# A change to a kernel

A Trainium2 kernel in Tile for eight cores. Each change is traced through the code before it is run; then its result is given, and at the end why.

## The inputs

From the reference program:

~~~python
kernel_name = 'mk_adaln_d1_jaxref_r8_78a280'
~~~

The reference program's inputs, by name, type and shape, before any split over the cores:

~~~text
L0_attn_x: bfloat16 [16, 256, 128]
L0_attn_time_decay: bfloat16 [1, 1, 128]
L0_attn_time_first: bfloat16 [1, 1, 128]
L0_attn_time_mix_k: bfloat16 [1, 1, 128]
L0_attn_time_mix_v: bfloat16 [1, 1, 128]
L0_attn_time_mix_r: bfloat16 [1, 1, 128]
L0_attn_Wk: bfloat16 [128, 128]
L0_attn_Wv: bfloat16 [128, 128]
L0_attn_Wr: bfloat16 [128, 128]
L0_attn_Wo: bfloat16 [128, 128]
L0_ffn_gate_w: bfloat16 [8, 128]
L0_ffn_w1: bfloat16 [8, 512, 128]
L0_ffn_w2: bfloat16 [8, 128, 512]
L0_ffn_w3: bfloat16 [8, 512, 128]
L0_c: bfloat16 [16, 128]
L0_wmod: bfloat16 [128, 768]
~~~

## The kernel

This version passes the check below.

~~~python
from contextlib import ExitStack
import concourse.bass as bass
from concourse.masks import make_identity
from concourse import mybir
F32 = mybir.dt.float32
BF16 = mybir.dt.bfloat16
F16 = mybir.dt.float16
U32 = mybir.dt.uint32
I32 = mybir.dt.int32
ALU = mybir.AluOpType
ACTF = mybir.ActivationFunctionType
AX = mybir.AxisListType
ET = mybir.EngineType
R8 = [list(range(8))]
EIGHT = ("core_a", "core_b", "hbm")
ORDER = """
dum st0 csx vf0 csa rsa0 csr rsb0 csm c2h xh0 c2l W1024 xt0 wt0 modm1 st1 modm2 wa0 vf1 wt1 wt2 wb0 gt0 vf2
wa1 mc0 moda gt1 modc rsa1 vf3 wb1 h0 g1 g2 vf4 mc4 gc0 rsb1 num wa2 W640 k0 xh1 wdx gs0 gc1 wdm wb2 g3 gs1
xt1 g4 sp0 wos gt2 v0 h1 dd0 gc2 ea10 k1 fa20 vcp0 fa10 gs2 ee10 ea20 fe20 r0 fe10 sp1 f2v0 ee20 sb0 nv0 v1
erA0 dd1 d1a0 sa0 erB0 r1 ea11 fa11 d1b0 vcp1 nu0 fe11 fa21 wot na0 ee11 d20 gwt fe21 rcA0 sb1 f2v1 erA1 rcB0
d1a1 ea21 yT0 sa1 woc ee21 nu1 W2944 wo0 erB1 d1b1 gwc x20 nv1 d21 s20 rcA1 rcB1 na1 r2a0 yT1 r2b0 tab xh20
W3328 wo1 x21 W512 xt20 s21 h20 h2f0 r2a1 W1152 A0 r2b1 A1 S0 gate0 xh21 S1 B0 A2 R0L M0 B1 S2 xt21 A3 R0ma
R0mb C1 R0Ln R0ia B2 R0D R0Z1 B3 h2f1 h21 A4 R0E S3 R0ib gate1 R0Z2 M2 R0X S4 A5 R1L R0T1 R0OH R1mb S5 R0T2
W384 A6 R1ib R1ma R0T3 R1Ln S6 A7 R1D R0E1 R1Z1 R1E R0E2 S7 R1Z2 W384 A8 R1ia R0sm M1 R1X S8 A9 R0rs R1T1 R1OH
R0OS R1T2 S9 W384 A10 R0wt M3 wb_mm1 S10 wtp0 R1T3 A11 wb_c1 R1E1 wr0 A12 R1E2 S11 wtd0 R1sm wb_mm0 X02 R1rs
S12 R1OS A13 X03 R1wt B4 wb_c0 wtp1 B5 M4 S13 B6 A14 C5 P0 A15 P1 B7 S14 D0 wr1 P2 S15 D1 wtd1 A16 P3 D2 M6
S16 D3 D4 M5 A17 A18 M7 S17 D5 D6 X04 S18 D7 A19 X05 A20 S19 B8 B9 X06 S20 M8 B10 A21 C9 X07 A22 M10 B11 S21
B12 M9 B13 C11 X100 M12 D8 X101 C13 D9 B14 M11 X102 S22 B15 M13 X103 D10 C14 M15 X104 B16 D11 X105 B17 M14
X106 D12 M16 X107 B18 D13 X110 M17 C18 D14 X111 B19 X112 D15 M18 B20 X113 M19 yb0 B21 X114 A23 C20 X115 ft0
D16 C21 X116 fo0 B22 D17 M20 X117 S23 A24 M21 bc0 B23 C22 D18 M23 S24 A25 B24 S25 D19 M22 A26 C24 B25 D20 S26
M24 A27 B26 C25 D21 A28 S27 M25 B27 out0 C26 D22 M27 A29 S28 B28 D23 M26 S29 D24 A30 C28 A31 B29 S30 M28 D25
S31 M29 B30 D26 yb10 B31 M30 D27 ft10 D28 M31 D29 D30 fo10 D31 bc10 yb11 ft11 fo11 bc11 out10 out11
"""
def input_shard_spec():
    return {
        "L0_attn_x": (EIGHT, None, None),
        "L0_c": (EIGHT, None),
        "L0_ffn_w1": (EIGHT, None, None),
        "L0_ffn_w2": (EIGHT, None, None),
        "L0_ffn_w3": (EIGHT, None, None),
    }
def kernel(tc, ins, outs):
    nc = tc.nc
    V, S, G, T, SP = nc.vector, nc.scalar, nc.gpsimd, nc.tensor, nc.sync
    x_in = ins["L0_attn_x"]
    out = outs[0]
    with (
        ExitStack() as wctx,
        tc.sbuf_pool(name="const", bufs=1) as cp,
        tc.sbuf_pool(name="wts", bufs=1) as wp,
        tc.sbuf_pool(name="att", bufs=2) as ap,
        tc.sbuf_pool(name="moe", bufs=14) as mp,
        tc.psum_pool(name="ps", bufs=2) as pp,
        tc.tile_pool(name="dram", bufs=1, space=bass.MemoryType.DRAM) as dp,
        tc.manual_schedule(engines={ET.PE, ET.Activation, ET.DVE, ET.Pool, ET.SP}),
    ):
        NB = {"A": 2, "K": 2, "R": 3, "Y": 1}
        def bank(tag, dt=F32, n=512):
            return pp.tile([128, n], dt, name="ps" + tag, tag=tag, bufs=NB[tag])
        S.preload_act_table_set("natural_log_exp_and_others")
        x = cp.tile([128, 2, 2, 128], BF16, name="x")
        wl = [wp.tile([128, 512], BF16, name=f"wl{m}") for m in range(3)]
        wq = [wp.tile([128, 128], BF16, name=f"wq{m}") for m in range(4)]
        wmod = wp.tile([128, 768], BF16, name="wmod")
        cT = cp.tile([128, 2], BF16, name="cT")
        vec = [cp.tile([128, 1], BF16, name=f"vec{i}") for i in range(5)]
        gw = wp.tile([8, 128], BF16, name="gw")
        VN = ("time_mix_k", "time_mix_v", "time_mix_r", "time_decay", "time_first")
        def ld_x(q, b):
            q.dma_start(out=x[:, b], in_=x_in[b].rearrange("(p j) c -> p j c", j=2))
        def ld_vec(q, i):
            q.dma_start(out=vec[i][:], in_=ins["L0_attn_" + VN[i]].rearrange("a b c -> c (a b)"))
        def ld_up(q, m, n):
            q.dma_start(out=wl[m][:].rearrange("p (j h) -> p j h", j=4), in_=ins[n][0].rearrange("(p j) h -> p j h", j=4))
        def ld_w(q, i):
            q.dma_start(out=wq[i][:], in_=ins["L0_attn_" + ("Wk", "Wv", "Wr", "Wo")[i]][:, :])
        warm = cp.tile([128, 512], BF16, name="warm")
        V.memset(warm[:], 0.0)
        identf = cp.tile([128, 128], F32, name="identf")
        make_identity(nc, identf[:])
        ident = cp.tile([128, 128], BF16, name="ident")
        V.tensor_copy(ident[:], identf[:])
        epst = cp.tile([128, 1], F32, name="epst")
        V.memset(epst[:], 1e-5)
        wall = [wp.tile([128, 8, 512], BF16, name=f"wall{m}") for m in range(3)]
        cw = wctx.enter_context(tc.collective(replica_groups=R8, shared_outs=[wa[:] for wa in wall], sems=3, stream="w"))
        ld_x(SP, 0)
        S.dma_start(out=cT[:], in_=ins["L0_c"].rearrange("b c -> c b"))
        ld_w(G, 1)
        ld_vec(SP, 0)
        S.dma_start(out=wmod[:], in_=ins["L0_wmod"][:, :])
        ld_w(G, 2)
        ld_up(SP, 0, "L0_ffn_w1")
        ld_w(S, 0)
        ld_x(SP, 1)
        ld_up(G, 1, "L0_ffn_w3")
        ld_vec(SP, 1)
        ld_vec(SP, 2)
        ld_vec(SP, 3)
        ld_vec(SP, 4)
        ld_w(SP, 3)
        SP.dma_start(out=gw[:], in_=ins["L0_ffn_gate_w"][:, :])
        SP.dma_start(out=wl[2][:], in_=ins["L0_ffn_w2"][0])
        nhalf = cp.tile([128, 1], F32, name="nhalf")
        V.memset(nhalf[:], -0.5)
        c38 = cp.tile([128, 1], F32, name="c38")
        V.memset(c38[:], 38.0)
        iotai = cp.tile([128, 8], U32, name="iotai")
        G.iota(iotai[:], pattern=[[1, 8]], base=0, channel_multiplier=0)
        st_ = [{n: ap.tile([128, 257], F32, name=n) for n in ("h", "pr", "sa", "sb")} for _ in range(2)]
        for s in st_:
            for n, v in (("h", 0.0), ("pr", -1e38), ("sa", 0.0), ("sb", 0.0)):
                V.memset(s[n][:, 0:1], v)
        wps = bank("Y")
        def dummy(n, cols=512):
            for _ in range(n):
                T.matmul(wps[:, 0:cols], lhsT=warm[:, 0:128], rhs=warm[:, 0:cols], start=True, stop=True)
        mod = cp.tile([128, 6, 2], F32, name="mod")
        vecf = cp.tile([128, 5], F32, name="vecf")
        wdec = cp.tile([128, 1], F32, name="wdec")
        nu = cp.tile([128, 1], F32, name="nu")
        wA = [wp.tile([128, 128], F32, name=f"wA{i}") for i in range(3)]
        wB = [wp.tile([128, 128], F32, name=f"wB{i}") for i in range(3)]
        def w_a(i):
            wqp = OPS["wqp"]
            S.activation(wA[i][:], wqp[:, i * 128 : (i + 1) * 128], ACTF.Copy, scale=vecf[:, i : i + 1])
        def w_b(i, act):
            wqp = OPS["wqp"]
            if act:
                S.activation(wB[i][:], wqp[:, i * 128 : (i + 1) * 128], ACTF.Copy, scale=om[:, i : i + 1])
                return
            V.tensor_sub(wB[i][:], wqp[:, i * 128 : (i + 1) * 128], wA[i][:])
        def to_f32(i):
            G.tensor_copy(vecf[:, i : i + 1], vec[i][:])
        def ln_stats(b, src):
            s = st_[b]
            st = ap.tile([128, 2, 6], F32, name="st")
            mv = ap.tile([128, 2, 2], F32, name="mv")
            for j in range(2):
                V.bn_stats(st[:, j], src[:, j])
            for j in range(2):
                V.bn_aggr(mv[:, j], st[:, j])
            s["mv"] = mv
        def ln_rs_a(b, pool_pow=False):
            s = st_[b]
            s["rs"] = rs = ap.tile([128, 2], F32, name="rs")
            if pool_pow:
                G.tensor_scalar_add(rs[:], s["mv"][:, :, 1], 1e-5)
            else:
                S.activation(rs[:], s["mv"][:, :, 1], ACTF.Ln, bias=epst[:])
        def ln_rs_b(b, pool_pow=False):
            rs = st_[b]["rs"]
            if pool_pow:
                G.tensor_tensor(rs[:], rs[:], nhalf[:].to_broadcast([128, 2]), ALU.pow)
            else:
                S.activation(rs[:], rs[:], ACTF.Exp, scale=-0.5)
        def ln_nm(b):
            s = st_[b]
            nm = ap.tile([128, 2], F32, name="nm")
            V.scalar_tensor_tensor(nm[:], s["mv"][:, :, 0], -1.0, s["rs"][:], ALU.mult, ALU.mult)
            s["nm"] = nm
        def ln_xh(b, src, act):
            s = st_[b]
            dst = ap.tile([128, 2, 128], F32, name="xh")
            for j in range(2):
                if act:
                    S.activation(dst[:, j], src[:, j], ACTF.Identity, bias=s["nm"][:, j : j + 1], scale=s["rs"][:, j : j + 1])
                else:
                    V.tensor_scalar(dst[:, j], src[:, j], s["mv"][:, j, 0:1], s["rs"][:, j : j + 1], ALU.subtract, ALU.mult)
            s["xh"] = dst
        def xh_t(b):
            s = st_[b]
            s["tp"] = bank("A")
            for j in range(2):
                T.transpose(s["tp"][:, j * 128 : (j + 1) * 128], s["xh"][:, j], identf[:])
        woT = wp.tile([128, 2, 128], F16, name="woT")
        gg = cp.tile([128, 2, 2], F32, name="gg")
        gwT = wp.tile([128, 8], F32, name="gwT")
        wog = cp.tile([128, 2, 128], F32, name="wog")
        def wo_scale():
            for b in range(2):
                S.activation(wog[:, b], wq[3][:], ACTF.Copy, scale=gg[:, 0, b : b + 1])
        wst, wpt = {}, {}
        def gather_t(m):
            pt = bank("R", BF16, 512)
            for j in range(4):
                src = wl[m][:, j * 128 : (j + 1) * 128] if m < 2 else wl[2][:].rearrange("p (q j) -> p j q", j=4)[:, j]
                T.transpose(pt[:, j * 128 : (j + 1) * 128], src, ident[:])
            wpt[m] = pt
        def gather_c(m, act):
            wst[m] = wp.tile([128, 512], BF16, name=f"wst{m}")
            if act:
                S.copy(wst[m][:], wpt[m][:])
            else:
                V.tensor_copy(wst[m][:], wpt[m][:])
        def gather_s(m):
            inc = cw.remote_dma_broadcast_einops(wall[m][:], wst[m][:], remote_sem=cw.sems[m], repeat="R p f -> S p R f")
            cw.wait_inc(cw.sems[m], inc, acquire=[wall[m][:]])
        x2 = cp.tile([128, 2, 2, 128], F32, name="x2")
        def h_(b):
            s = st_[b]
            S.activation(s["h"][:, 1:257].rearrange("c (p j) -> c j p", j=2), s["tp"][:, 0:256].rearrange("c (j p) -> c j p", j=2),
                         ACTF.Identity, bias=mod[:, 0, b : b + 1], scale=mod[:, 1, b : b + 1])
        def proj(b, i):
            s = st_[b]
            if i == 0:
                s["k"] = bank("K")[:, 0:256]
            elif i == 1:
                s["vr"] = bank("R")
            dst = s["k"] if i == 0 else s["vr"][:, (i - 1) * 256 : i * 256]
            T.matmul(dst, lhsT=wA[i][:], rhs=s["h"][:, 1:257], start=True, stop=False)
            T.matmul(dst, lhsT=wB[i][:], rhs=s["h"][:, 0:256], start=False, stop=True)
        def att(n, dt=F32):
            return ap.tile([128, 256], dt, name=n)
        def scan_p(b):
            s = st_[b]
            V.tensor_tensor_scan(s["pr"][:, 1:257], wdec[:].to_broadcast([128, 256]), s["k"], -1e38, ALU.add, ALU.max)
        def dd(b):
            s = st_[b]
            s["d"] = att("d")
            V.tensor_sub(s["d"][:], s["k"], s["pr"][:, 0:256])
        def v_copy(b):
            s = st_[b]
            s["v"] = att("v")
            S.copy(s["v"][:], s["vr"][:, 0:256])
        def scan_b(b):
            s = st_[b]
            V.tensor_tensor_scan(s["sb"][:, 1:257], s["f1"][:], s["f2"][:], 0.0, ALU.mult, ALU.add)
        def f2v_(b, eng):
            s = st_[b]
            s["f2v"] = att("f2v")
            eng.tensor_mul(s["f2v"][:], s["f2"][:], s["v"][:] if "v" in s else s["vr"][:, 0:256])
        def scan_a(b):
            s = st_[b]
            V.tensor_tensor_scan(s["sa"][:, 1:257], s["f1"][:], s["f2v"][:], 0.0, ALU.mult, ALU.add)
        def den2(b):
            s = st_[b]
            V.scalar_tensor_tensor(s["den"][:], s["er"][:], 1.0, s["den"][:], ALU.add, ALU.mult)
        def nv_(b, eng):
            s = st_[b]
            s["nv"] = att("nv")
            eng.tensor_mul(s["nv"][:], s["e2"][:], s["v"][:] if "v" in s else s["vr"][:, 0:256])
        def num_(b, eng):
            s = st_[b]
            s["num"] = att("num")
            eng.tensor_mul(s["num"][:], s["e1"][:], s["sa"][:, 0:256])
        def num_add(b, eng):
            s = st_[b]
            eng.tensor_add(s["num"][:], s["num"][:], s["nv"][:])
        def yT_(b, eng):
            s = st_[b]
            s["yT"] = att("yT", F16)
            eng.tensor_mul(s["yT"][:], s["num"][:], s["den"][:])
        def wo_mm(b):
            s = st_[b]
            s["po"] = bank("A")
            for j in range(2):
                T.matmul(s["po"][:, j * 128 : (j + 1) * 128], lhsT=s["yT"][:].rearrange("d (p j) -> d j p", j=2)[:, j], rhs=woT[:, b], start=True, stop=True)
        def x2_(b):
            V.tensor_add(x2[:, b], st_[b]["po"][:, 0:256].rearrange("p (j c) -> p j c", j=2), x[:, b])
        def gate(b):
            s = st_[b]
            lp = bank("A")
            for j in range(2):
                T.matmul(lp[:, j * 8 : (j + 1) * 8], lhsT=s["h2f"][:, j * 128 : (j + 1) * 128], rhs=gwT[:], start=True, stop=True)
            s["lp"] = lp
        def route_ops(b, exp):
            s = st_[b]
            sh = [128, 2, 2, 8]
            L, Ln, m8 = (ap.tile([128, 2, 8], F32, name=n) for n in ("L", "Ln", "m8"))
            i8 = ap.tile([128, 2, 8], U32, name="i8")
            D, Z, OH, E = (ap.tile(sh, F32, name=n) for n in ("D", "Z", "OH", "E"))
            sm = ap.tile([128, 2, 2], F32, name="sm")
            wt = ap.tile([128, 2, 8], BF16, name="wt")
            s["wt"] = wt
            Lb = L[:].unsqueeze(2).to_broadcast(sh)
            Mb = m8[:, :, 0:2].unsqueeze(3).to_broadcast(sh)
            return {
                "L": lambda: V.tensor_copy(L[:], s["lp"][:, 0:16].rearrange("p (j e) -> p j e", j=2)),
                "ma": lambda: V.max(m8[:, 0], L[:, 0]),
                "mb": lambda: V.max(m8[:, 1], L[:, 1]),
                "D": lambda: V.tensor_sub(D[:], Lb, Mb),
                "E": lambda: V.tensor_scalar(E[:], D[:], 0.0, 1.0 if exp else 0.5, ALU.min, ALU.mult),
                "X": lambda: S.activation(E[:], E[:], ACTF.Exp if exp else ACTF.Tanh),
                "ia": lambda: V.max_index(i8[:, 0], m8[:, 0], L[:, 0]),
                "ib": lambda: V.max_index(i8[:, 1], m8[:, 1], L[:, 1]),
                "Ln": lambda: V.tensor_scalar_mul(Ln[:], L[:], -1.0),
                "Z1": lambda: V.tensor_tensor(Z[:], Ln[:].unsqueeze(2).to_broadcast(sh), Mb, ALU.max),
                "OH": lambda: V.tensor_tensor(OH[:], iotai[:].unsqueeze(1).unsqueeze(1).to_broadcast(sh),
                                              i8[:, :, 0:2].unsqueeze(3).to_broadcast(sh), ALU.is_equal),
                "Z2": lambda: V.scalar_tensor_tensor(Z[:], D[:], 50.0, Z[:], ALU.mult, ALU.add),
                "T1": lambda: V.tensor_scalar(D[:], E[:], -1.0, 1.0, ALU.mult, ALU.add),
                "T2": lambda: V.reciprocal(D[:], D[:]),
                "T3": lambda: V.scalar_tensor_tensor(E[:], E[:], 1.0, D[:], ALU.add, ALU.mult),
                "E1": lambda: V.scalar_tensor_tensor(E[:], Z[:], 0.0, E[:], ALU.is_ge, ALU.mult),
                "E2": lambda: V.scalar_tensor_tensor(E[:, :, 1], OH[:, :, 0], 0.0, E[:, :, 1], ALU.is_equal, ALU.mult),
                "sm": lambda: V.reduce_sum(sm[:], E[:], axis=AX.X),
                "rs": lambda: V.reciprocal(sm[:], sm[:]),
                "OS": lambda: V.tensor_tensor(OH[:], OH[:], sm[:].unsqueeze(3).to_broadcast(sh), ALU.mult),
                "wt": lambda: V.tensor_add(wt[:], OH[:, :, 0], OH[:, :, 1]),
            }
        o = cp.tile([128, 2, 2, 128], BF16, name="o")
        og = [wp.tile([128, 8, 256], BF16, name="og0")]
        oh = [wp.tile([64, 8, 256], BF16, name=f"oh{h}") for h in range(2)]
        wtB = [cp.tile([128, 8, 256], BF16, name=f"wtB{b}") for b in range(2)]
        NPE = 2
        ACT_WB, ACT_GC = (), (1, 2)
        NPOST = 2
        wbs = {}
        def route_mm(i):
            wbs[i] = wb = bank("A")
            for e in range(2):
                for j in range(2):
                    T.matmul(wb[:, e * 256 + j * 128 : e * 256 + (j + 1) * 128],
                             lhsT=st_[0]["wt"][:, j, 2 * i + e : 2 * i + e + 1].to_broadcast([128, 128]), rhs=ident[:], start=True, stop=True)
        def route_c(i):
            S.copy(wtB[0][:, 2 * i : 2 * i + 2], wbs[i][:].rearrange("p (e t) -> p e t", e=2))
        wrs = [ap.tile([8, 256], BF16, name="wr") for _ in range(2)]
        def dram_t(b):
            wbs["t", b] = bank("A", BF16, 512)
            for j in range(2):
                T.transpose(wbs["t", b][0:8, j * 128 : (j + 1) * 128], st_[b]["wt"][:, j], ident[:])
        def dram_c(b):
            V.tensor_copy(wrs[b][:], wbs["t", b][0:8, 0:256])
        def dram_d(b):
            e0 = 2 * NPE if b == 0 else 0
            wd = dp.tile([8, 256], BF16, name=f"wd{b}")
            SP.dma_start(out=wd[e0:8], in_=wrs[b][e0:8])
            SP.dma_start(out=wtB[b][:, e0:8], in_=wd[e0:8].unsqueeze(0).to_broadcast([128, 8 - e0, 256]))
        yacc = {}
        xes = {}
        hsq = {}
        pbs = {}
        sls = {}
        pas = {}
        def tok(t, h):
            return t[:].rearrange("c (j p) -> c j p", j=2)[:, :, h * 64 : (h + 1) * 64]
        def up(tag, w, rhs, e, q, half):
            ps = bank(tag)
            for k in range(4 if half else 2):
                fc = k if half else 2 * q + k
                n = 128 if half else 256
                dst = ps[:, k * n : (k + 1) * n]
                if half:
                    dst = dst.rearrange("f (j p) -> f j p", j=2)
                T.matmul(dst, lhsT=wall[w][:, e, fc * 128 : (fc + 1) * 128], rhs=rhs, start=True, stop=True)
            return ps
        def up_a1(b, e, q):
            h2 = st_[b]["h2"]
            pas[b, e, q] = up("K", 0, tok(h2, q) if b else h2[:], e, q, b)
        def up_a2(b, e, q):
            sl = mp.tile([128, 512], BF16, name="sl")
            S.activation(sl[:], pas[b, e, q][:], ACTF.Silu)
            sls[b, e, q] = sl
        def xe_(b, e):
            xe = mp.tile([128, 256], BF16, name="xe")
            G.tensor_mul(xe[:], wtB[b][:, e], st_[b]["h2"][:])
            xes[b, e] = xe
        def xe_half(e, h):
            xe = mp.tile([128, 2, 64], BF16, name="xeh")
            G.tensor_mul(xe[:], wtB[1][:, e].rearrange("c (j p) -> c j p", j=2)[:, :, h * 64 : (h + 1) * 64], tok(st_[1]["h2"], h))
            xes[1, e, h] = xe
        def up_b(b, e, q):
            if b:
                rhs = xes[1, e, q][:]
            else:
                rhs = (st_[0]["h2"] if e < NPOST else xes[0, e])[:]
            pbs[b, e, q] = up("R", 1, rhs, e, q, b)
        def mult(b, e, q):
            pb, sl = pbs[b, e, q], sls[b, e, q]
            hh = mp.tile([128, 512], BF16, name="hh")
            V.tensor_mul(hh[:], pb[:], sl[:])
            hsq[b, e, q] = hh
        def b_copy(b, e, q):
            bs = mp.tile([128, 512], BF16, name="bs")
            S.copy(bs[:], pbs[b, e, q][:])
            pbs[b, e, q] = bs
        def post_scale(b, e, q):
            hh = hsq[b, e, q]
            h3 = mp.tile([128, 512], BF16, name="h3")
            V.tensor_mul(h3[:].rearrange("p (k t) -> p k t", k=2), hh[:].rearrange("p (k t) -> p k t", k=2),
                         wtB[b][:, e].unsqueeze(1).to_broadcast([128, 2, 256]))
            hsq[b, e, q] = h3
        def down(b, e, q):
            if (e, q) == (0, 0):
                yacc[b] = bank("Y")[:, 0:256]
            for k in range(4 if b else 2):
                fc = k if b else 2 * q + k
                n = 128 if b else 256
                T.matmul(yacc[b][:, q * 128 : (q + 1) * 128] if b else yacc[b], lhsT=wall[2][:, e, fc * 128 : (fc + 1) * 128],
                         rhs=hsq[b, e, q][:, k * n : (k + 1) * n], start=e == 0 and fc == 0, stop=e == 7 and fc == 3)
        def half_y(h):
            yb = mp.tile([128, 128], BF16, name="ybh")
            S.activation(yb[:], yacc[1][:, h * 128 : (h + 1) * 128], ACTF.Copy, scale=gg[:, 1, 1:2])
            OPS["ybh", h] = yb
        def half_t(h):
            OPS["fph", h] = fp = bank("A", BF16, 512)
            for j in range(2):
                T.transpose(fp[h * 64 : (h + 1) * 64, j * 128 : (j + 1) * 128], OPS["ybh", h][:, j * 64 : (j + 1) * 64], ident[:])
        def half_o(h):
            r = slice(h * 64, (h + 1) * 64)
            V.tensor_add(o[r, 1], OPS["fph", h][r, 0:256].rearrange("p (j c) -> p j c", j=2), x2[r, 1])
        def half_s(h):
            co = OPS["co"]
            inc = co.remote_dma_broadcast_einops(oh[h][:], o[h * 64 : (h + 1) * 64, 1].rearrange("p j c -> p (j c)"), remote_sem=co.sems[h], repeat="R p f -> S p R f")
            co.wait_inc(co.sems[h], inc, acquire=[oh[h][:]])
        def half_out(h):
            SP.dma_start(out=out.rearrange("(r b) (p j) c -> b p r (j c)", b=2, j=2)[1][h * 64 : (h + 1) * 64], in_=oh[h][:])
        def finish1(b):
            yb = mp.tile([128, 256], BF16, name="yb")
            S.activation(yb[:], yacc[b], ACTF.Copy, scale=gg[:, 1, b : b + 1])
            st_[b]["yb"] = yb
        def finish_t(b):
            yb = st_[b]["yb"]
            st_[b]["fp"] = fp = bank("A", BF16, 512)
            for j in range(2):
                T.transpose(fp[:, j * 128 : (j + 1) * 128], yb[:, j * 128 : (j + 1) * 128], ident[:])
        def finish_o(b):
            V.tensor_add(o[:, b], st_[b]["fp"][:, 0:256].rearrange("p (j c) -> p j c", j=2), x2[:, b])
        def finish_s(b):
            with tc.collective(replica_groups=R8, shared_outs=[og[b][:]], sems=1, stream=f"o{b}") as cc:
                inc = cc.remote_dma_broadcast_einops(og[b][:], o[:, b].rearrange("p j c -> p (j c)"), remote_sem=cc.sems[0], repeat="R p f -> S p R f")
                cc.wait_inc(cc.sems[0], inc, acquire=[og[b][:]])
        def finish_out(b):
            SP.dma_start(out=out.rearrange("(r b) (p j) c -> b p r (j c)", b=2, j=2)[b], in_=og[b][:])
        nw = cp.tile([128, 1], F32, name="nw")
        om = cp.tile([128, 3], F32, name="om")
        cs = cp.tile([128, 2], F32, name="cs")
        cs2 = cp.tile([128, 2, 2], BF16, name="cs2")
        gsg = cp.tile([128, 2, 2], F32, name="gsg")
        graw = mod[:, 2:6:3]
        OPS = {}
        def mod_mm(r):
            if r[0] == 0:
                OPS["modp"] = bank("K")[:, 0:12].rearrange("p (i b) -> p i b", i=6)
            modp = OPS["modp"]
            for i in r:
                for hl in range(2):
                    T.matmul(modp[:, i], lhsT=wmod[:, i * 128 : (i + 1) * 128], rhs=cs2[:, hl], start=hl == 0, stop=hl == 1)
        def wd_neg():
            G.tensor_copy(nw[:], wdec[:])
            G.tensor_scalar_mul(wdec[:], wdec[:], -1.0)
        def act_exp(t, scale=1.0):
            S.activation(t[:], t[:], ACTF.Exp, scale=scale)
        def wo_t1():
            OPS["wop"] = wop = bank("A")
            for b in range(2):
                T.transpose(wop[:, b * 128 : (b + 1) * 128], wog[:, b], identf[:])
        def gw_t1():
            OPS["gwp"] = gwp = bank("A", BF16, 512)
            T.transpose(gwp[:, 0:8], gw[:], ident[0:8, 0:8])
        def wqp_t(i):
            if i == 0:
                OPS["wqp"] = bank("A", BF16, 512)
            T.transpose(OPS["wqp"][:, i * 128 : (i + 1) * 128], wq[i][:], ident[:])
        OPS.update({
            "dum": lambda: dummy(7),
            "csx": lambda: S.activation(cs[:], cT[:], ACTF.Exp, scale=-1.0),
            "csa": lambda: V.tensor_scalar_add(cs[:], cs[:], 1.0),
            "csr": lambda: V.reciprocal(cs[:], cs[:]),
            "csm": lambda: V.tensor_mul(cs[:], cs[:], cT[:]),
            "c2h": lambda: V.tensor_copy(cs2[:, 0], cs[:]),
            "c2l": lambda: V.tensor_sub(cs2[:, 1], cs[:], cs2[:, 0]),
            "modm1": lambda: mod_mm(range(2)),
            "modm2": lambda: mod_mm(range(2, 6)),
            "mc0": lambda: V.tensor_copy(mod[:, 0], OPS["modp"][:, 0]),
            "moda": lambda: V.tensor_scalar_add(mod[:, 1], OPS["modp"][:, 1], 1.0),
            "modc": lambda: V.tensor_copy(mod[:, 2:6], OPS["modp"][:, 2:6]),
            "mc4": lambda: V.tensor_scalar_add(mod[:, 4], mod[:, 4], 1.0),
            "wdx": lambda: S.activation(wdec[:], vecf[:, 3:4], ACTF.Exp),
            "wdm": wd_neg,
            "num": lambda: G.tensor_scalar_mul(nu[:], vecf[:, 4:5], -1.0),
            "g1": lambda: V.tensor_scalar(gsg[:], graw, 0.0, 2.0, ALU.is_ge, ALU.mult),
            "g2": lambda: V.tensor_scalar(gg[:], graw, 0.25, None, ALU.max),
            "g3": lambda: V.scalar_tensor_tensor(gg[:], graw, -1.0, gg[:], ALU.mult, ALU.max),
            "g4": lambda: V.scalar_tensor_tensor(gg[:], gsg[:], -1.0, gg[:], ALU.add, ALU.mult),
            "wos": wo_scale,
            "wot": wo_t1,
            "woc": lambda: S.copy(woT[:], OPS["wop"][:, 0:256].rearrange("p (b c) -> p b c", b=2)),
            "gwt": gw_t1,
            "gwc": lambda: S.copy(gwT[:], OPS["gwp"][:, 0:8]),
            "tab": lambda: S.preload_act_table_set("silu_and_others"),
        })
        for i in range(5):
            OPS[f"vf{i}"] = lambda i=i: to_f32(i)
        for i in range(3):
            OPS[f"wt{i}"] = lambda i=i: wqp_t(i)
            OPS[f"wa{i}"] = lambda i=i: w_a(i)
            OPS[f"wb{i}"] = lambda i=i: w_b(i, i in ACT_WB)
            OPS[f"om{i}"] = lambda i=i: G.tensor_scalar(om[:, i : i + 1], vecf[:, i : i + 1], -1.0, 1.0, ALU.mult, ALU.add)
            OPS[f"gt{i}"] = lambda i=i: gather_t(i)
            OPS[f"gc{i}"] = lambda i=i: gather_c(i, i in ACT_GC)
            OPS[f"gs{i}"] = lambda i=i: gather_s(i)
        steps = [(0, e, q) for e in range(8) for q in range(2)] + [(1, e, h) for h in range(2) for e in range(8)]
        def batch_ops(b):
            s = st_[b]
            def new(k, dt=F32):
                s[k] = att(k, dt)
                return s[k]
            e_f2v, e_nv, e_nu, e_na, e_d1, e_yT = (
                (G, G, V, G, G, G) if b == 0 else (G, G, G, V, V, V)
            )
            act_xh1, act_ea, act_xh2, pool_r2, exp_rt, act_fa, dve_rc, act_h2f = ((False, False, False, False, False, False, False, False) if b == 0 else (False, True, False, True, False, False, False, False))
            r = {
                "st": lambda: ln_stats(b, x[:, b]),
                "rsa": lambda: ln_rs_a(b),
                "rsb": lambda: ln_rs_b(b),
                "nm": lambda: ln_nm(b),
                "xh": lambda: ln_xh(b, x[:, b], act_xh1),
                "xt": lambda: xh_t(b),
                "h": lambda: h_(b),
                "k": lambda: proj(b, 0),
                "v": lambda: proj(b, 1),
                "r": lambda: proj(b, 2),
                "sp": lambda: scan_p(b),
                "dd": lambda: dd(b),
                "fa1": (lambda: S.activation(new("f1")[:], s["d"][:], ACTF.Relu, bias=nw[:])) if act_fa else lambda: V.tensor_scalar(new("f1")[:], s["d"][:], wdec[:], 0.0, ALU.subtract, ALU.max),
                "fa2": (lambda: S.activation(new("f2")[:], s["d"][:], ACTF.Relu, bias=wdec[:], scale=-1.0)) if act_fa else lambda: V.tensor_scalar(new("f2")[:], s["d"][:], wdec[:], 0.0, ALU.subtract, ALU.min),
                "fe1": lambda: act_exp(s["f1"], -1.0),
                "fe2": lambda: act_exp(s["f2"], -1.0 if act_fa else 1.0),
                "ee1": lambda: act_exp(s["e1"], -1.0),
                "ee2": lambda: act_exp(s["e2"], -1.0 if act_ea else 1.0),
                "erA": lambda: S.activation(new("er")[:], s["vr"][:, 256:512], ACTF.Relu, bias=c38[:]),
                "erB": lambda: S.activation(s["er"][:], s["er"][:], ACTF.Exp, scale=-1.0, bias=c38[:]),
                "vcp": lambda: v_copy(b),
                "sb": lambda: scan_b(b),
                "f2v": lambda: f2v_(b, e_f2v),
                "sa": lambda: scan_a(b),
                "nv": lambda: nv_(b, e_nv),
                "nu": lambda: num_(b, e_nu),
                "na": lambda: num_add(b, e_na),
                "d1a": lambda: e_d1.tensor_mul(new("den")[:], s["e1"][:], s["sb"][:, 0:256]),
                "d1b": lambda: e_d1.tensor_add(s["den"][:], s["den"][:], s["e2"][:]),
                "d2": lambda: den2(b),
                "rcA": lambda: S.activation(s["den"][:], s["den"][:], ACTF.Ln),
                "rcB": (lambda: V.reciprocal(s["den"][:], s["den"][:])) if dve_rc else lambda: act_exp(s["den"], -1.0),
                "yT": lambda: yT_(b, e_yT),
                "wo": lambda: wo_mm(b),
                "x2": lambda: x2_(b),
                "s2": lambda: ln_stats(b, x2[:, b]),
                "r2a": lambda: ln_rs_a(b, pool_r2),
                "r2b": lambda: ln_rs_b(b, pool_r2),
                "nm2": lambda: ln_nm(b),
                "xh2": lambda: ln_xh(b, x2[:, b], act_xh2),
                "xt2": lambda: xh_t(b),
                "h2": lambda: S.activation(ht("h2", BF16)[:], s["tp"][:, 0:256], ACTF.Identity, bias=mod[:, 3, b : b + 1], scale=mod[:, 4, b : b + 1]),
                "h2f": (lambda: S.activation(ht("h2f", F32)[:], s["tp"][:, 0:256], ACTF.Identity, bias=mod[:, 3, b : b + 1], scale=mod[:, 4, b : b + 1])) if act_h2f else lambda: V.tensor_scalar(ht("h2f", F32)[:], s["tp"][:, 0:256], mod[:, 4, b : b + 1], mod[:, 3, b : b + 1], ALU.mult, ALU.add),
                "gate": lambda: gate(b),
                "yb": lambda: finish1(b),
                "ft": lambda: finish_t(b),
                "fo": lambda: finish_o(b),
                "bc": lambda: finish_s(b),
                "out": lambda: finish_out(b),
            }
            def ht(n, dt):
                s[n] = ap.tile([128, 256], dt, name=n)
                return s[n]
            if act_ea:
                r["ea1"] = lambda: S.activation(new("e1")[:], s["d"][:], ACTF.Relu, bias=vecf[:, 4:5])
                r["ea2"] = lambda: S.activation(new("e2")[:], s["d"][:], ACTF.Relu, bias=nu[:], scale=-1.0)
            else:
                r["ea1"] = lambda: V.tensor_scalar(new("e1")[:], s["d"][:], vecf[:, 4:5], 0.0, ALU.add, ALU.max)
                r["ea2"] = lambda: V.tensor_scalar(new("e2")[:], s["d"][:], vecf[:, 4:5], 0.0, ALU.add, ALU.min)
            for k, f in r.items():
                OPS[f"{k}{b}"] = f
            for k, f in route_ops(b, exp_rt).items():
                OPS[f"R{b}{k}"] = f
            for e in range(8 * (b == 0)):
                OPS[f"X{b}{e}"] = lambda e=e: xe_(b, e)
        for b in range(2):
            batch_ops(b)
        for n, t in enumerate(steps):
            OPS[f"A{n}"] = lambda t=t: up_a1(*t)
            OPS[f"S{n}"] = lambda t=t: up_a2(*t)
            OPS[f"B{n}"] = lambda t=t: up_b(*t)
            OPS[f"C{n}"] = lambda t=t: b_copy(*t)
            OPS[f"M{n}"] = lambda t=t: mult(*t)
            OPS[f"P{n}"] = lambda t=t: post_scale(*t)
            OPS[f"D{n}"] = lambda t=t: down(*t)
        for i in range(NPE):
            OPS[f"wb_mm{i}"] = lambda i=i: route_mm(i)
            OPS[f"wb_c{i}"] = lambda i=i: route_c(i)
        for b in range(2):
            OPS[f"wtp{b}"] = lambda b=b: dram_t(b)
            OPS[f"wr{b}"] = lambda b=b: dram_c(b)
            OPS[f"wtd{b}"] = lambda b=b: dram_d(b)
        for h in range(2):
            OPS[f"yb1{h}"] = lambda h=h: half_y(h)
            OPS[f"ft1{h}"] = lambda h=h: half_t(h)
            OPS[f"fo1{h}"] = lambda h=h: half_o(h)
            OPS[f"bc1{h}"] = lambda h=h: half_s(h)
            OPS[f"out1{h}"] = lambda h=h: half_out(h)
            for e in range(8):
                OPS[f"X1{h}{e}"] = lambda h=h, e=e: xe_half(e, h)
        for name in ORDER.split():
            if name[0] == "W":
                dummy(int(name[1:]) // 128, 128)
                continue
            if name == "bc0":
                wctx.close()
            OPS[name]()
            if name == "bc0":
                co = wctx.enter_context(tc.collective(replica_groups=R8, shared_outs=[t[:] for t in oh], sems=2, stream="oh"))
                OPS["co"] = co
        wctx.close()
~~~

## The check

Each version is built for the chip and then run in the instruction-level simulator with its race detector on. The run must end, and the outputs must be finite and agree with the reference within bounds. A version can fail by a data race, a semaphore race, a deadlock, NaN or inf, wrong values, a read of memory that it has not written, or a refusal by the build. The simulator fills memory that was never written with NaN and refuses most reads of bytes that still belong to an earlier tile. Tile gives a tile its slot at its first write; tiles of one tag take their slots in the order in which the code first writes them, while other ready work may be reordered; a deadlock over slots is found when the kernel is built. The race detector takes semaphore waits and drains, with what follows from them, as order. Queue order serves between TensorE's matmuls and transposes, except in the row-tile case below; on another engine it does not order a compute instruction's write after an earlier compute instruction's read, whatever the distance. It also counts as data races, when nothing orders them, two engines on one PSUM bank and 32-partition quadrant, reads included; two matmuls from different row tiles of one tiling mode into one bank and quadrant; and two Pool instructions in which different Q7 cores both read or both write the same 16 partitions, the cores being counted from each operand's start partition. A wait on an engine's compute instruction covers its earlier compute instructions. Most reads of SBUF or PSUM bytes last written under another tensor's name are refused, padding included.

## Change 1, to the kernel above

~~~diff
--- before.py
+++ after.py
@@ -14,22 +14,22 @@
 R8 = [list(range(8))]
 EIGHT = ("core_a", "core_b", "hbm")
 ORDER = """
-dum st0 csx vf0 csa rsa0 csr rsb0 csm c2h xh0 c2l W1024 xt0 wt0 modm1 st1 modm2 wa0 vf1 wt1 wt2 wb0 gt0 vf2
-wa1 mc0 moda gt1 modc rsa1 vf3 wb1 h0 g1 g2 vf4 mc4 gc0 rsb1 num wa2 W640 k0 xh1 wdx gs0 gc1 wdm wb2 g3 gs1
-xt1 g4 sp0 wos gt2 v0 h1 dd0 gc2 ea10 k1 fa20 vcp0 fa10 gs2 ee10 ea20 fe20 r0 fe10 sp1 f2v0 ee20 sb0 nv0 v1
-erA0 dd1 d1a0 sa0 erB0 r1 ea11 fa11 d1b0 vcp1 nu0 fe11 fa21 wot na0 ee11 d20 gwt fe21 rcA0 sb1 f2v1 erA1 rcB0
-d1a1 ea21 yT0 sa1 woc ee21 nu1 W2944 wo0 erB1 d1b1 gwc x20 nv1 d21 s20 rcA1 rcB1 na1 r2a0 yT1 r2b0 tab xh20
-W3328 wo1 x21 W512 xt20 s21 h20 h2f0 r2a1 W1152 A0 r2b1 A1 S0 gate0 xh21 S1 B0 A2 R0L M0 B1 S2 xt21 A3 R0ma
-R0mb C1 R0Ln R0ia B2 R0D R0Z1 B3 h2f1 h21 A4 R0E S3 R0ib gate1 R0Z2 M2 R0X S4 A5 R1L R0T1 R0OH R1mb S5 R0T2
-W384 A6 R1ib R1ma R0T3 R1Ln S6 A7 R1D R0E1 R1Z1 R1E R0E2 S7 R1Z2 W384 A8 R1ia R0sm M1 R1X S8 A9 R0rs R1T1 R1OH
-R0OS R1T2 S9 W384 A10 R0wt M3 wb_mm1 S10 wtp0 R1T3 A11 wb_c1 R1E1 wr0 A12 R1E2 S11 wtd0 R1sm wb_mm0 X02 R1rs
-S12 R1OS A13 X03 R1wt B4 wb_c0 wtp1 B5 M4 S13 B6 A14 C5 P0 A15 P1 B7 S14 D0 wr1 P2 S15 D1 wtd1 A16 P3 D2 M6
-S16 D3 D4 M5 A17 A18 M7 S17 D5 D6 X04 S18 D7 A19 X05 A20 S19 B8 B9 X06 S20 M8 B10 A21 C9 X07 A22 M10 B11 S21
-B12 M9 B13 C11 X100 M12 D8 X101 C13 D9 B14 M11 X102 S22 B15 M13 X103 D10 C14 M15 X104 B16 D11 X105 B17 M14
-X106 D12 M16 X107 B18 D13 X110 M17 C18 D14 X111 B19 X112 D15 M18 B20 X113 M19 yb0 B21 X114 A23 C20 X115 ft0
-D16 C21 X116 fo0 B22 D17 M20 X117 S23 A24 M21 bc0 B23 C22 D18 M23 S24 A25 B24 S25 D19 M22 A26 C24 B25 D20 S26
-M24 A27 B26 C25 D21 A28 S27 M25 B27 out0 C26 D22 M27 A29 S28 B28 D23 M26 S29 D24 A30 C28 A31 B29 S30 M28 D25
-S31 M29 B30 D26 yb10 B31 M30 D27 ft10 D28 M31 D29 D30 fo10 D31 bc10 yb11 ft11 fo11 bc11 out10 out11
+dum st0 csx vf0 csa rsa0 om0 csr rsb0 csm c2h xh0 c2l W1024 xt0 wt0 modm1 st1 modm2 wb0 vf1 wa0 gt0 moda mc0
+vf2 wt1 rsa1 modc wt2 gc0 h0 gt1 vf3 g1 g2 rsb1 gs0 mc4 vf4 wa2 g3 k0 xh1 num wa1 wdx gc1 wb1 wdm g4 wb2 xt1
+wos gs1 sp0 v0 h1 dd0 k1 ea10 vcp0 fa20 ee10 fa10 fe20 ea20 r0 fe10 sp1 ee20 sb0 nv0 v1 erA0 dd1 d1a0 f2v0
+erB0 r1 fa11 ea11 fa21 d1b0 vcp1 sa0 fe21 gt2 fe11 d20 nu0 wot ea21 f2v1 gwt rcA0 sb1 na0 woc rcB0 sa1 ee11
+yT0 erA1 d1a1 ee21 nu1 erB1 W2560 wo0 d1b1 gc2 x20 nv1 d21 gwc s20 gs2 rcA1 rcB1 na1 r2a0 yT1 r2b0 tab xh20
+W3712 wo1 xt20 x21 h2f0 h20 s21 W1024 gate0 A0 r2a1 R0L A1 r2b1 R0mb S0 R0ma B0 R0Ln R0ib R0D B1 R0Z1 R0ia S1
+R0E B2 R0Z2 R0OH xh21 A2 R0X A3 S2 M0 xt21 S3 R0T1 A4 h2f1 B3 h21 A5 R0T2 S4 gate1 M1 S5 A6 R0T3 R1L R0E1 R1mb
+R1ma S6 A7 R0E2 R1ib R1D R0sm R1Ln R1E S7 R0rs W384 A8 R1Z1 R1ia R0OS R1Z2 R1X R1OH S8 A9 R0wt R1T1 M2 wb_mm1
+S9 wtp0 R1T2 A10 wb_c1 wr0 A11 R1T3 M3 S10 wtd0 wb_mm0 X02 S11 R1E1 A12 X03 R1E2 B4 wb_c0 R1sm B5 R1rs M4 S12
+A13 B6 C5 R1OS A14 P0 B7 S13 P1 D0 P2 C7 D1 P3 A15 S14 D2 M6 D3 S15 D4 M5 A16 M7 A17 S16 R1wt D5 wtp1 X04 D6
+S17 wr1 D7 A18 wtd1 X05 B8 S18 B9 X06 M8 B10 C9 A19 X07 A20 M10 S19 B11 B12 M9 C11 B13 M12 D8 S20 D9 B14 M11
+C13 B15 M14 D10 D11 D12 M13 A21 M15 D13 S21 D14 A22 X100 D15 X101 S22 B16 X102 A23 yb0 M16 B17 X103 S23 B18
+X104 ft0 A24 C17 X105 fo0 B19 X106 D16 S24 M17 X107 B20 C18 M19 A25 X110 D17 X111 S25 A26 M18 X112 B21 M20 S26
+B22 X113 D18 X114 C22 M21 D19 X115 B23 D20 M22 X116 B24 M23 X117 B25 bc0 A27 C25 M24 D21 A28 S27 B26 M25 D22
+S28 M26 A29 B27 S29 D23 M27 A30 yb10 B28 S30 D24 M28 A31 B29 out0 S31 D25 M29 B30 D26 B31 M30 D27 D28 M31 D29
+D30 ft10 D31 fo10 yb11 bc10 ft11 fo11 bc11 out10 out11
 """
 def input_shard_spec():
     return {
@@ -304,7 +304,7 @@
         oh = [wp.tile([64, 8, 256], BF16, name=f"oh{h}") for h in range(2)]
         wtB = [cp.tile([128, 8, 256], BF16, name=f"wtB{b}") for b in range(2)]
         NPE = 2
-        ACT_WB, ACT_GC = (), (1, 2)
+        ACT_WB, ACT_GC = (0,), (1, 2)
         NPOST = 2
         wbs = {}
         def route_mm(i):
@@ -498,7 +498,7 @@
                 s[k] = att(k, dt)
                 return s[k]
             e_f2v, e_nv, e_nu, e_na, e_d1, e_yT = (
-                (G, G, V, G, G, G) if b == 0 else (G, G, G, V, V, V)
+                (V, G, G, G, G, G) if b == 0 else (V, G, G, V, V, G)
             )
             act_xh1, act_ea, act_xh2, pool_r2, exp_rt, act_fa, dve_rc, act_h2f = ((False, False, False, False, False, False, False, False) if b == 0 else (False, True, False, True, False, False, False, False))
             r = {
~~~

### Trace

1. The hunks.
   - `ORDER`: the instruction order is rewritten. One new name, `om0`, appears; `wb0` now precedes `wa0`; dummy counts change (`W2944`→`W2560`, `W3328 ... W512 ... W1152`→`W3712 ... W1024`); the C set becomes 5, 7, 9, 11, 13, 17, 18, 22, 25, so `C1` and others go. All PSUM tags (A 2, K 2, R 3, Y 1), the 14-slot `mp` tags and the 2-slot `ap` tags are touched.
   - `ACT_WB = (0,)`: `wb0` becomes an ACT instruction reading `om[:, 0:1]`.
   - Engine tuple: f2v0, f2v1 go to Vector; nu0 goes to Pool; yT1 goes to Pool.

2. Are the bytes of `om` written before they are read? The writer is `G.tensor_scalar(om[:, i : i + 1], vecf[...], -1.0, 1.0, ALU.mult, ALU.add)`, giving 1 - mix. The order has `vf0 ... om0 ... wt0 ... wb0`: vecf column 0, om column 0, the wqp transpose, then the read. Only column 0 is read. `wb0` no longer reads wA[0], so running before `wa0` is harmless. The value wq·(1 - m) equals wq - wq·m up to rounding. ACT reading PSUM bf16 with a [128,1] scale has the form `w_a` uses, and the Trainium skill (PSUM) lets ScalarE read any dtype there. Closed.

3. Does a moved Pool operand lie in PSUM? `nu0` multiplies e1 and sa, both SBUF. `yT1` multiplies num and den, both SBUF. `nv` on Pool selects `s["v"][:] if "v" in s else s["vr"]`; the choice falls when the op is called. `vcp0` precedes `nv0`, and `vcp1` precedes `nv1`, so SBUF is chosen. The f2v ops on Vector also follow their vcp. All Pool operands here start at partition 0, so each Q7 core keeps its own 16 partitions. Closed.

4. Tag A in write order: xt0, wt0 (wqp), xt1, wot, gwt, wo0, wo1, xt20, gate0, xt21, gate1, wb_mm1, wtp0, wb_mm0, wtp1, ft0, ft10, ft11. It is enough for each that the readers of the tile two before it stand earlier.
   - xt1 needs `h0`: earlier. wot needs all of wa0-2 and wb0-2: `wb2 xt1 wos` is well before wot. gwt needs `h1`, wo0 needs `woc`, wo1 needs `gwc`, xt20 needs `x20`: all earlier.
   - gate0 needs `x21`: `wo1 xt20 x21 ... gate0`. xt21 needs `h2f0 h20`; gate1 needs `R0L`; wb_mm1 needs `h2f1 h21`; wtp0 needs `R1L`.
   - wb_mm0 needs `wb_c1`: `wb_c1 wr0 ... wtd0 wb_mm0`. wtp1 needs `wr0`, ft0 needs `wb_c0`, ft10 needs `wr1`, ft11 needs `fo0`.
   No cycle.

5. Tag K: modp, k0, k1, A0... k1 needs moda, mc0 and modc; A0 needs `sp0 dd0`, A1 needs `sp1 dd1`. After that A_n needs S_(n-2). First trips: `S0 ... S1 ... A2 R0X A3`. Middle: `S15 D4 M5 A16 M7 A17`, `S18 ... A19 ... A20`. Late: `S26 ... A27 ... A28`, `A31` after `S29`. Each holds.

6. Tag R (three slots): gt0, gt1, v0, v1, gt2, B0, B1, B2... v1 needs `gc0`; gt2 needs `gc1`, which stands before `wb1`; B0 needs `vcp0 erA0`; B1 needs `vcp1 erA1`; B2 needs `gc2`.
   From then on it is enough for B_n that the reader of B_(n-3), C if copied, else M, stands earlier. B3 after M0; B5 after M2; B8 after C5; B12 after `C9`; `C11 B13 M12 ... B14 M11 C13 B15`: B14 has C11 and B15 has M12; B16 has C13; `C17 ... B20`; `C18 ... B21`; B23 after `M20`; B25 after `C22`; B28 after `C25`; B31 after M28. Removing C1 leaves M1 as PSUM reader of B1, and M1 precedes B4. Closed.

7. Tag Y: one slot, used by wps, then yacc[0] at D0, then yacc[1] at D16. The last dummy is `W384 A8`, before D0. `D15 ... yb0 ... D16` has the reader of yacc[0] before the third tile. For batch 1, D24 sets `start` in the same bank; could it clear an open half? D23 finishes half 0 before D24 on TensorE's queue, where matmuls complete in program order; the Trainium skill (PSUM) says only bits are cleared, not data. `yb10` now sits between D23 and D24; Tile orders same-bank accesses within a tensor, and D24 depends there on an ACT instruction with D23 behind it.

8. The 14-slot tags. For S_n it is enough that the reader M_(n-14) stands earlier: S19 has M5, S25 has M11 (`C13` region), S27 has M13, S31 has M17. The hh writes go 0,1,2,3,4,6,5,7,8,10,9,12,11,14,13,...; the fifteenth is M13, needing P0, long past. The fifteenth xeh is X116, needing B16, past. C counts nine. No stall.

9. Expert data order. `wb_c1` precedes X02 and X03; `wb_c0` precedes P0. `wtd0` precedes X04-X07. Each X0e precedes its B: `X05 B8`, `X06 M8 B10`, `X07 ... B14`. `R1wt D5 wtp1 ... wr1 ... wtd1` precedes X100. X100-X117 each precede B16-B31; `X100 D15 X101 S22 B16` is the tightest. M's inputs: M5 after C5, M7 after C7, M9 after C9, M11 after C11, M13 after C13, M17, M18, M22, M25 after theirs. D_n follows M_n throughout, P0-P3 precede D0-D3: `P0 ... P1 D0 P2 C7 D1 P3 ... D2`.

10. Attention chain. Batch 0: `fa20 ee10 fa10 fe20 ea20 r0 fe10 sp1 ee20 sb0 nv0`, then d1a0 (e1, sb), f2v0, d1b0, sa0, d20 (er from `erB0`), nu0, rcA0, na0, rcB0, yT0. Every producer is earlier. Batch 1: fe21, fe11, f2v1, sb1, sa1, ee11, d1a1, ee21, nu1, erB1, d1b1, nv1, d21, rcA1, rcB1, na1, yT1. Also sound. Weights: wa1 before wb1, wa2 before wb2, both before v0 and r0; wa0 and wb0 before k0. `mod`: `moda mc0 ... h0`, `modc ... g1 g2 ... mc4 ... g3 ... g4 ... wos`. `tab` follows r2b0, the last Exp/Ln; r2a1 and r2b1 use Pool.

11. Routing. D is overwritten by T1; its other reader Z2 stands before T1 in both batches (`R0Z2 ... R0T1`, `R1Z2 ... R1T1`). E2 reads OH before OS overwrites it. ia and ib precede OH. sm, rs, OS, wt follow in that order.

12. Collectives. gs0, gs1, gs2 follow gc0-2 and precede `bc0`, which closes the first context. bc0 follows fo0; bc10 follows fo10; bc11 follows fo11. gs2 is now later, still before D0's read of wall[2]; the wait is given by `acquire=[wall[m][:]]`. All cores run the same order. SP meets wtd0 and wtd1 before out0, so no output wait blocks them. How the broadcast occupies an engine is not printed; nothing shown makes the new positions circular.

13. Weighing. Every reader or slot release stands earlier in the written order than the instruction that needs it, so waits point backward, and semaphores remain Tile's. The riskiest new access is `om[:, 0:1]` read by `wb0`, closed by `om0` after `vf0` and before `wb0`. The forecast is a pass.

Verdict before the run: it passes the check (chance of passing: 88 in 100).

### Result

The version passed the check.

## Why change 1 passed

A near version read memory that it had not written, or went out of bounds:

~~~text
concourse.bass_interp.WorkerFailure: Worker process crashed during simulation: 1 (exit code 1), 2 (exit code 1), 3 (exit code 1), 4 (exit code 1), 5 (exit code 1), 6 (exit code 1), 7 (exit code 1), 8 (exit code 1)
Worker 1 raised RuntimeError: Attempt to read data for sbuf tensor wA1_192 (id: 45) accessed memory that's uninitialized
(The other workers' errors are in this exception's `raised`, and on stderr.)
~~~

From that version to this one (the hunks that bear on the fault; one other is left out):

~~~diff
--- before.py
+++ after.py
@@ -15,20 +15,20 @@
 EIGHT = ("core_a", "core_b", "hbm")
 ORDER = """
-dum st0 csx vf0 csa rsa0 csr rsb0 csm c2h nm0 c2l xh0 W512 modm1 modm2 mc0 moda gt0 modc wt0 g2 xt0 g1 st1 wa0
-vf1 wt1 om1 wt2 h0 gt1 vf2 g3 mc4 wb0 rsa1 vf3 g4 gc0 k0 wa2 vf4 wb1 gs0 wb2 num rsb1 wdx wos xh1 wdm v0 sp0
-wa1 gc1 xt1 dd0 vcp0 gs1 r0 h1 fa20 ea10 fe20 fa10 ee10 k1 ea20 f2v0 fe10 ee20 sb0 erA0 v1 nv0 sp1 erB0 d1a0
-sa0 r1 vcp1 dd1 d1b0 fa11 gt2 nu0 erA1 fa21 wot d20 fe11 gwt ea21 fe21 na0 ea11 rcA0 sb1 ee11 f2v1 rcB0 d1a1
-woc yT0 ee21 sa1 gc2 nv1 d1b1 erB1 W3200 wo0 x20 gwc nu1 d21 s20 rcA1 gs2 rcB1 na1 r2a0 yT1 r2b0 tab xh20
-W3072 wo1 x21 W512 xt20 s21 h20 h2f0 r2a1 W1152 A0 r2b1 A1 S0 gate0 xh21 S1 B0 A2 R0L M0 B1 S2 xt21 A3 R0ma
-R0Ln C1 R0mb h2f1 B2 B3 h21 R0D A4 R0Z1 R0ia R0E S3 gate1 R0Z2 R0ib M2 R0X S4 A5 R1L R0T1 R0OH R1mb S5 R0T2
-W384 A6 R1ma R1Ln R0T3 R1D S6 A7 R1Z1 R0E1 R1E R1Z2 S7 R0E2 R1ia W384 A8 R1ib R0sm M1 R1X S8 A9 R0rs R1T1 R1OH
-R0OS R1T2 S9 W384 A10 R0wt M3 wb_mm1 S10 wtp0 R1T3 A11 wb_c1 R1E1 wr0 A12 R1E2 S11 wtd0 R1sm wb_mm0 X02 R1rs
-S12 R1OS A13 X03 R1wt B4 wb_c0 B5 M4 S13 A14 B6 S14 wtp1 P0 A15 wr1 B7 C5 P1 D0 wtd1 P2 S15 A16 D1 P3 S16 D2
-M6 D3 D4 M5 A17 A18 M7 S17 D5 D6 X04 S18 D7 A19 X05 A20 S19 B8 B9 X06 S20 M8 B10 A21 C9 X07 A22 M10 B11 S21
-B12 X100 M9 B13 C11 X101 M12 D8 S22 X102 D9 B14 M11 X103 C13 B15 X104 D10 C14 M15 X105 D11 B16 X106 B17 M13
-X107 C16 D12 M14 X110 B18 M17 D13 X111 C18 B19 X112 M16 D14 C19 X113 B20 M18 D15 X114 M20 B21 X115 yb0 A23
-X116 B22 M19 S23 D16 X117 M21 D17 C22 A24 B23 S24 M22 D18 A25 C23 B24 D19 S25 M23 A26 B25 C24 D20 A27 C25 M24
-B26 S27 ft0 M25 D21 D22 S26 fo0 B27 D23 C26 bc0 M27 A28 yb10 A29 S28 B28 M26 ft10 D24 S29 M28 A30 B29 S30 fo10
-A31 D25 M29 S31 bc10 B30 D26 M30 B31 D27 D28 M31 out0 D29 D30 D31 yb11 ft11 out10 fo11 bc11 out11
+dum st0 csx vf0 csa rsa0 om0 csr rsb0 csm c2h xh0 c2l W1024 xt0 wt0 modm1 st1 modm2 wb0 vf1 wa0 gt0 moda mc0
+vf2 wt1 rsa1 modc wt2 gc0 h0 gt1 vf3 g1 g2 rsb1 gs0 mc4 vf4 wa2 g3 k0 xh1 num wa1 wdx gc1 wb1 wdm g4 wb2 xt1
+wos gs1 sp0 v0 h1 dd0 k1 ea10 vcp0 fa20 ee10 fa10 fe20 ea20 r0 fe10 sp1 ee20 sb0 nv0 v1 erA0 dd1 d1a0 f2v0
+erB0 r1 fa11 ea11 fa21 d1b0 vcp1 sa0 fe21 gt2 fe11 d20 nu0 wot ea21 f2v1 gwt rcA0 sb1 na0 woc rcB0 sa1 ee11
+yT0 erA1 d1a1 ee21 nu1 erB1 W2560 wo0 d1b1 gc2 x20 nv1 d21 gwc s20 gs2 rcA1 rcB1 na1 r2a0 yT1 r2b0 tab xh20
+W3712 wo1 xt20 x21 h2f0 h20 s21 W1024 gate0 A0 r2a1 R0L A1 r2b1 R0mb S0 R0ma B0 R0Ln R0ib R0D B1 R0Z1 R0ia S1
+R0E B2 R0Z2 R0OH xh21 A2 R0X A3 S2 M0 xt21 S3 R0T1 A4 h2f1 B3 h21 A5 R0T2 S4 gate1 M1 S5 A6 R0T3 R1L R0E1 R1mb
+R1ma S6 A7 R0E2 R1ib R1D R0sm R1Ln R1E S7 R0rs W384 A8 R1Z1 R1ia R0OS R1Z2 R1X R1OH S8 A9 R0wt R1T1 M2 wb_mm1
+S9 wtp0 R1T2 A10 wb_c1 wr0 A11 R1T3 M3 S10 wtd0 wb_mm0 X02 S11 R1E1 A12 X03 R1E2 B4 wb_c0 R1sm B5 R1rs M4 S12
+A13 B6 C5 R1OS A14 P0 B7 S13 P1 D0 P2 C7 D1 P3 A15 S14 D2 M6 D3 S15 D4 M5 A16 M7 A17 S16 R1wt D5 wtp1 X04 D6
+S17 wr1 D7 A18 wtd1 X05 B8 S18 B9 X06 M8 B10 C9 A19 X07 A20 M10 S19 B11 B12 M9 C11 B13 M12 D8 S20 D9 B14 M11
+C13 B15 M14 D10 D11 D12 M13 A21 M15 D13 S21 D14 A22 X100 D15 X101 S22 B16 X102 A23 yb0 M16 B17 X103 S23 B18
+X104 ft0 A24 C17 X105 fo0 B19 X106 D16 S24 M17 X107 B20 C18 M19 A25 X110 D17 X111 S25 A26 M18 X112 B21 M20 S26
+B22 X113 D18 X114 C22 M21 D19 X115 B23 D20 M22 X116 B24 M23 X117 B25 bc0 A27 C25 M24 D21 A28 S27 B26 M25 D22
+S28 M26 A29 B27 S29 D23 M27 A30 yb10 B28 S30 D24 M28 A31 B29 out0 S31 D25 M29 B30 D26 B31 M30 D27 D28 M31 D29
+D30 ft10 D31 fo10 yb11 bc10 ft11 fo11 bc11 out10 out11
 """
 def input_shard_spec():
@@ -305,5 +305,5 @@
         wtB = [cp.tile([128, 8, 256], BF16, name=f"wtB{b}") for b in range(2)]
         NPE = 2
-        ACT_WB, ACT_GC = (1,), (1, 2)
+        ACT_WB, ACT_GC = (0,), (1, 2)
         NPOST = 2
         wbs = {}
~~~

The change makes `wb0` an ACT instruction that reads `om[:, 0:1]`, so it no longer needs `wA[0]`, and the order puts it before `wa0`. That removes one of the reasons for `wA` to be written early. The matmul in `proj`, `T.matmul(dst, lhsT=wA[i][:], rhs=s["h"][:, 1:257], start=True, stop=False)`, still reads `wA[i]`, so `wa0` must precede `k0`, and `wa1` must precede `v0`.

The printed order keeps both: `wb0 vf1 wa0 gt0 ... k0`, and `wa1 wdx gc1 wb1 ... sp0 v0`. `om0` also precedes `wb0`.

The near version shows what this prevents. It had `ACT_WB` with 1, so `wb1` took its scale from `om` and did not read `wA[1]`, and its order ran `v0 sp0 wa1 gc1`. `v0` therefore read `wA[1]` before any instruction had written it. The message names the tensor `wA1_192` as uninitialized; it does not name the instruction, but with `wb1` on ACT only the first matmul of `proj(b, 1)` reads `wA[1]`, and of those only `v0` stood before `wa1`.

The rule that memory must be written before it is read comes from the check and the message. Tile can only take dependencies from accesses in the order the code traces them, so a write traced after the read does not feed it.

On a chip. No chip run of this version is shown, and a pass in the simulator leaves that open.

The trace in hindsight. The forecast was right. Step 10 decided it: "wa1 before wb1, wa2 before wb2, both before v0 and r0; wa0 and wb0 before k0" is the order the near version broke. Step 13 ranked `om[:, 0:1]` as the riskiest access, and the near run shows the `wA` read needed equal care, but step 10 had closed it.

Step 1 is false in "One new name": `C7` and `C17` are also new to the order; step 9 does check both. Step 9's quotes `X05 B8` and `X06 M8 B10` do not pair an expert with its own matmul: `X05` feeds `B10` and `X06` feeds `B12`, which stand later still, so its conclusion holds.

Step 11 names only `Z2` as a reader of `D` before `T1`; `E` reads it too. Both stand earlier in both batches, so its conclusion holds.

Step 12 rested on unprinted broadcast internals. The pass settles that its new positions do not hang in the simulator; `cw.wait_inc` itself only declares a count and holds no engine.

To carry over. When an instruction is switched to a form that no longer reads an earlier product, and the order is rewritten, check every other reader of that product, such as the matmul here, still comes after its write in the traced order.
